# A change to a kernel

A Trainium2 kernel in raw Bass. Each change is traced through the code before it is run; then its result is given, and at the end why.

## The inputs

From the reference program:

~~~python
kernel_name = 'mk_pixart_seq_d4_seqx_r8_2be6e0'
~~~

The reference program's inputs, by name, type and shape:

~~~text
x: float32 [8, 56, 128]
ctx_1024: float32 [8, 1500, 128]
cond_1024: float32 [8, 128]
L0_xcond_Wq: float32 [128, 128]
L0_xcond_bq: float32 [128]
L0_xcond_Wkv: float32 [128, 256]
L0_xcond_bkv: float32 [256]
L0_xcond_Wp: float32 [128, 128]
L0_xcond_bp: float32 [128]
L0_xcond_Wss_q: float32 [128, 256]
L0_xcond_bss_q: float32 [256]
L0_xcond_Wss_kv: float32 [128, 256]
L0_xcond_bss_kv: float32 [256]
L1_xcond_ln_gamma: float32 [128]
L1_xcond_ln_beta: float32 [128]
L1_xcond_Wq: float32 [128, 128]
L1_xcond_Wk: float32 [128, 128]
L1_xcond_Wv: float32 [128, 128]
L1_xcond_router_W: float32 [384, 3]
L1_xcond_router_b: float32 [3]
L1_xcond_e_w1: float32 [3, 384, 256]
L1_xcond_e_b1: float32 [3, 256]
L1_xcond_e_w2: float32 [3, 256, 128]
L1_xcond_e_b2: float32 [3, 128]
L1_xcond_gate_w1: float32 [384, 128]
L1_xcond_gate_b1: float32 [128]
L1_xcond_gate_w2: float32 [128, 128]
L1_xcond_gate_b2: float32 [128]
L1_xcond_out_w: float32 [128, 128]
L1_xcond_out_b: float32 [128]
L2_xcond_W_mod: float32 [128, 768]
L2_xcond_b_mod: float32 [768]
L2_xcond_W_qkv: float32 [128, 384]
L2_xcond_b_qkv: float32 [384]
L2_xcond_W_proj: float32 [128, 128]
L2_xcond_b_proj: float32 [128]
L2_xcond_W_qc: float32 [128, 128]
L2_xcond_b_qc: float32 [128]
L2_xcond_W_kvc: float32 [128, 256]
L2_xcond_b_kvc: float32 [256]
L2_xcond_W_cproj: float32 [128, 128]
L2_xcond_b_cproj: float32 [128]
L2_xcond_W_mlp1: float32 [128, 512]
L2_xcond_b_mlp1: float32 [512]
L2_xcond_W_mlp2: float32 [512, 128]
L2_xcond_b_mlp2: float32 [128]
L3_xcond_adaln_w: float32 [128, 768]
L3_xcond_adaln_b: float32 [768]
L3_xcond_qkv_w: float32 [128, 384]
L3_xcond_qkv_b: float32 [384]
L3_xcond_sa_proj_w: float32 [128, 128]
L3_xcond_sa_proj_b: float32 [128]
L3_xcond_q_w: float32 [128, 128]
L3_xcond_q_b: float32 [128]
L3_xcond_kv_w: float32 [128, 256]
L3_xcond_kv_b: float32 [256]
L3_xcond_ca_proj_w: float32 [128, 128]
L3_xcond_ca_proj_b: float32 [128]
L3_xcond_fc1_w: float32 [128, 512]
L3_xcond_fc1_b: float32 [512]
L3_xcond_fc2_w: float32 [512, 128]
L3_xcond_fc2_b: float32 [128]
~~~

## The kernel

This version passes the check below. Parts that the changes do not touch are left out, as marked.

~~~python
from contextlib import ExitStack
import concourse.bass as bass
import numpy as np
from concourse import mybir
F32 = mybir.dt.float32
BF16 = mybir.dt.bfloat16
ALU = mybir.AluOpType
ACT = mybir.ActivationFunctionType
AX = mybir.AxisListType
B, LQ, D = 8, 56, 128
S = 1500
NH, HD = 16, 8
NT = B * LQ
NC = 12
CK = S // NC
KB = 500
NJ = S // KB
# ... lines 18 to 24 left out
SLOTS = [(0, 0), (0, 1), (0, 2), (1, 0), (1, 1), (2, 0)]
# ... lines 26 to 33 left out
E_N = 3
# ... lines 35 to 65 left out
MOD = {m[0]: n for n, m in enumerate(MODS)}
# ... lines 67 to 81 left out
ANCHORED = [*[("L1_router_W", e, "router_b", e) for e in range(E_N)], ("L1_gate_w1", 0, "L1_gate_b1", 0),
# ... lines 83 to 90 left out
REPLICA = 16 * len(SLOTS)
# ... lines 92 to 99 left out
class Ticks:
    def __init__(self, sem, names):
        assert len(set(names)) == len(names), [n for n in names if names.count(n) > 1]
        self.sem, self.names, self.at = sem, names, 0
    def done(self, ins, name):
        assert self.names[self.at] == name, (self.names[self.at], name)
        self.at += 1
        return ins.then_inc(self.sem, 1)
    def after(self, name):
        return self.names.index(name) + 1
class Periods:
    def __init__(self, sem, steps):
        self.sem, self.names, self.leads = sem, [n for n, _ in steps], [d for _, d in steps]
# ... lines 113 to 119 left out
    def done(self, ins, name):
        i = self.names.index(name)
        assert i >= self.at, name
        step = i + 1 - self.at
        assert self.has[self.leads[i]] and not any(self.has[d] for d in self.leads[self.at:i]), name
        self.at = i + 1
        if not any(self.has[d] for d in self.leads[i + 1:]):
            step += len(self.names) - i - 1
            self.at = len(self.names)
        return ins.then_inc(self.sem, step)
# ... lines 130 to 134 left out
    def after(self, name, n):
        return n * len(self.names) + self.place(name, 0)
def wait_steps(eng, n, *steps):
    last = {}
    for plan, name, d in steps:
        last[plan] = max(last.get(plan, -9999), plan.place(name, d))
# ... lines 141 to 149 left out
def later_periods(body, eng, after_first=None):
# ... lines 151 to 162 left out
def pixart_program(nc, ctx_nat, ctx_T, x_T, cond_T, weights, vectors, identity, out):
    ctx = ExitStack()
    with ctx:
# ... lines 166 to 169 left out
        def sem(name):
            return ctx.enter_context(nc.semaphore(name))
# ... lines 172 to 174 left out
        ident = sb("ident", [D, D])
        cond_sb = sb("cond_sb", [D, B])
# ... lines 177 to 179 left out
        mean_mat = sb("mean_mat", [D, D])
# ... lines 181 to 215 left out
        anchors = sb("anchors", [D, len(ANCHORED), B])
        score_ps = pb("score_ps", [D, 2, 2, 512])
        oacc_ps = pb("oacc_ps", [D, 512])
        ring_ps = pb("ring_ps", [D, RING, 512])
# ... lines 220 to 223 left out
        def vec(name, j=0, half=False):
            at = V_AT[name] + j
            return (vec_half if half else vec_sb)[:, at:at + 1]
# ... lines 227 to 236 left out
        def window(c):
            return D if c < NC - 1 else CK
# ... lines 239 to 242 left out
        def mod(name):
            return mod_sb[:, MOD[name], :].unsqueeze(2).broadcast_to([D, B, LQ])
# ... lines 245 to 248 left out
        minus_half_keys = sb("minus_half_keys", [CK, NC])
        eps_keys = sb("eps_keys", [CK, 2, NC])
        minus_one_keys = sb("minus_one_keys", [CK, NC])
        consts_ready = sem("constants_ready")
        settled = sem("settled")
        ev_t = T(6)
# ... lines 255 to 260 stand in the diff
            return slice(FIRST_ROW + slot, FIRST_ROW + slot + 15 * ROW_STEP + 1, ROW_STEP)
        def load_context(sp, to, n, loaded):
            sp.dma_start(to[0:NAT_SPLIT, :, :], ctx_nat[n, 0:NAT_SPLIT]).then_inc(loaded, 16)
            sp.dma_start(to[NAT_SPLIT:CK, :, :], ctx_nat[n, NAT_SPLIT:CK]).then_inc(loaded, 16)
        def stack_queries(sp, ready, stacked, parts=range(3)):
            for part in parts:
                ready(sp, part)
                for slot, (_, qpart) in enumerate(SLOTS):
                    if qpart == part:
                        sp.dma_start(qstack[slot_rows(slot), 0:PAIRS * B * QB]
                                     .rearrange("r (p k) -> r p k", p=PAIRS),
                                     qpart_sb[:, part, :, :, :].rearrange("r b e q -> r (b e q)"))\
                            .then_inc(stacked, 16)
        def stack_keys(sp, src, part, u, cols, stacked):
            for slot, (kpart, _) in enumerate(SLOTS):
                if kpart == part:
                    sp.dma_start(kstack[slot_rows(slot), u, :, cols], src[:, part, cols])\
                        .then_inc(stacked, 16)
        class Heads:
            def __init__(self, tag, wkey, wval, bkey, bval, hat, modulated=False):
                self.tag, self.wkey, self.wval, self.bkey, self.bval = tag, wkey, wval, bkey, bval
                self.hat, self.modulated = hat, modulated
# ... lines 283 to 326 left out
                for eng, order in self.orders.items():
                    for which in (False, True):
                        steps = [(n, lead(n)) for n in order if context(eng, n) == which]
                        kind = "context" if which else "attention"
                        self.plans[eng, which] = Periods(sem(f"{tag}_{eng}_{kind}_done"), steps) if steps else None
                self.loaded = [sem(f"{tag}_contextT_loaded{u}") for u in range(2)] if not hat else None
                self.nat_loaded = [sem(f"{tag}_context_loaded{u}") for u in range(2)] if hat else None
                self.stacked = [[sem(f"{tag}_keys_stacked{u}_columns{j}") for j in J] for u in range(2)]
# ... lines 335 to 356 left out
            def context_T(self, u):
                return ctxT_sb[:, :] if self.hat else nat_sb[:, u, :, :].rearrange("p c k -> p (c k)")[:, 0:S]
            def at(self, eng, name, d=0):
                return self.plans[eng, self.context(eng, name)], name, d
            def after(self, eng, name, n):
                plan = self.at(eng, name)[0]
                return plan.sem, plan.after(name, n)
            def done(self, eng, ins, name):
                self.at(eng, name)[0].done(ins, name)
# ... lines 366 to 393 left out
            def pe_step(self, pe):
                def emit(name, batch, prev, cur, nxt):
                    n, u, half = batch
                    free = self.ring_read(name) if name in self.bank else []
                    ps = ring_ps[:, self.bank[name], :] if name in self.bank else None
                    if name[0] == "T":
                        wait_steps(pe, n, self.at("pool", f"hat{name[1:]}"), *free)
# ... lines 401 to 404 left out
                    elif name[0] == "K":
                        j = int(name[1:])
                        if self.loaded and j == 0:
                            pe.wait_ge(self.loaded[u], 16 * (half + 1))
                        wait_steps(pe, n, *([self.at("act", f"T{j}")] if self.hat else []), *free)
# ... lines 410 to 423 left out
                    elif name[0] == "M":
                        j, p = (int(t) for t in name[1:].split("."))
                        if p == 0:
                            pe.wait_ge(self.stacked[u][j], REPLICA * (half + 1))
                        if name == self.mm[0]:
                            pe.wait_ge(self.qstacked, REPLICA)
# ... lines 430 to 433 left out
                    elif name[0] == "S":
# ... lines 435 to 438 left out
                        elif prev:
                            need.append(self.at("act", f"E{NC - 2 + c}", -1))
                        wait_steps(pe, n, *need)
                        for p in range(PAIRS):
                            at = (p % 4) * 2 * LQ
                            last = pe.matmul(score_ps[0:window(c), c % 2, p // 4, at:at + 2 * LQ],
                                             kstack[:, u, p, c * CK:c * CK + window(c)],
                                             queries(p, n), start=True, stop=True)
                    elif name[0] == "P":
# ... lines 448 to 451 left out
                        def attend(c, g, tile, at):
                            h0, nh = GROUPS[g]
                            return pe.matmul(oacc_ps[tile * GW:(tile + 1) * GW, at:at + nh * LQ],
                                             val_sb[0:CK, u, c, g * GW:(g + 1) * GW],
                                             prob_sb[0:CK, c % PROBS, h0 * LQ:(h0 + nh) * LQ],
                                             start=(c == 0 and g < 4), stop=(c >= NC - 2), skip_group_check=True)
                        for c in (2 * k, 2 * k + 1):
                            for g in range(4):
                                attend(c, g, g, 0)
                        for c in (2 * k, 2 * k + 1):
# ... lines 462 to 467 stand in the diff
                            pe.transpose(ps[0:LQ, 128 * i:128 * i + D], o_sb[:, i * LQ:(i + 1) * LQ], ident[:, :])
                        for i in (3, 4):
                            at = 384 + 64 * (i - 3)
# ... lines 471 to 476 stand in the diff
                    self.done("pe", last, name)
                return emit
            def act_step(self, act):
                def emit(name, batch, prev, cur, nxt):
                    n, u, half = batch
                    ps = ring_ps[:, self.bank[name], :] if name in self.bank else None
                    if name[0] == "T":
# ... lines 484 to 487 left out
                        if self.modulated:
                            ins = act.activation(dst, src, ACT.Identity,
                                                 bias=mod_sb[:, MOD["L0.shift_kv"], bass.ds(n, 1)],
# ... lines 491 to 493 left out
                    elif name[0] in "kK":
                        j = int(name[-1])
                        cols, src = slice(j * KB, (j + 1) * KB), ring_ps[:, self.bank[f"K{j}"], 0:KB]
                        if name[0] == "k":
                            act.wait_ge(*self.after("pe", f"K{j}", n))
                            if nxt:
                                act.wait_ge(self.stacked[1 - u][j], REPLICA * (half + 1 if u else half))
                                wait_steps(act, n, self.at("pool", f"k2.{j}", -1))
# ... lines 502 to 532 left out
            def dve_step(self, dve):
                def view(base, off, dims):
                    return bass.AP(tensor=base.tensor, offset=base.offset + off, ap=[list(base.ap[0])] + dims)
                def emit(name, batch, prev, cur, nxt):
                    n, u, half = batch
# ... lines 538 to 551 left out
                    elif name == "part1":
                        ins = dve.scalar_tensor_tensor(maxparts[:, :, 1], max1[:, :], -1.0, maxb[:, :],
# ... lines 554 to 567 left out
                    elif name == "norm0":
                        dve.wait_ge(*self.after("dve", "sum1", n))
                        ins = dve.tensor_tensor(view(on_sb[:, :], 0, [[8, 3], [24, 4], [1, 8]]),
                                                view(ps_ot, 0, [[136, 3], [GW, 4], [1, 8]]),
                                                view(osum_r[:, :], 0, [[1, 3], [3, 4], [0, 8]]), ALU.mult)
                    elif name == "norm1":
                        ins = dve.tensor_tensor(view(on_sb[:, :], 96, [[8, 2], [16, 2], [1, 8]]),
# ... lines 575 to 582 left out
            def pool_step(self, pool):
                def emit(name, batch, prev, cur, nxt):
                    n, u, half = batch
                    if name == "deps":
                        if nxt:
                            pool.wait_ge(*self.after("pool", f"hat{NJ - 1}", n - 1))
                        pool.wait_ge(stats_kept, STATS_AT[n] + 1 if self.modulated and isinstance(n, int) else B)
                        settle(pool)
                        ins = pool.tensor_tensor(norm_now[:, 2, :], ctx_mv[:, n, :, 1],
                                                 eps_keys[:, 0 if self.modulated else 1, :], ALU.add)
                    elif name == "dpow":
                        pool.wait_ge(*self.after("pool", "deps", n))
                        ins = pool.tensor_tensor(norm_now[:, 0, :], norm_now[:, 2, :], minus_half_keys[:, :], ALU.pow)
                    elif name == "norm":
                        settle(pool)
                        ins = pool.tensor_tensor(norm_now[:, 1, :], ctx_mv[:, n, :, 0], minus_one_keys[:, :], ALU.mult)
                    elif name[0:3] == "hat":
                        j = int(name[3:])
                        if j == 0:
                            pool.wait_ge(*self.after("pool", "norm", n))
                            pool.wait_ge(self.nat_loaded[u], NAT_DMAS * (half + 1))
                            if nxt:
                                pool.wait_ge(*self.after("pe", f"T{NJ - 1}", n - 1))
# ... lines 606 to 609 left out
                    else:
# ... lines 611 to 613 left out
                        if name[0] == "r":
                            pool.wait_ge(*self.after("act", f"K{j}", n))
                            ins = pool.tensor_tensor(rest, rest, part_sb[:, 0, cols], ALU.subtract)
# ... lines 617 to 620 left out
                        else:
                            pool.wait_ge(*self.after("pool", f"k1.{j}", n))
                            ins = pool.tensor_tensor(part_sb[:, 2, cols], rest, part_sb[:, 1, cols], ALU.subtract)
# ... lines 624 to 627 left out
            def first_context(self, eng, engine, third=None):
                only = None if third is None else lambda name: name[0] in ("T", "kK", "V")[third]
                self.first_part(eng, engine, only, third in (None, 0), third in (None, 2))
            def first_part(self, eng, engine, only, starts=False, ends=False):
                self.run(eng, engine, self.emitter(eng)(engine), None, None, None, (0, 0, 0), only, starts, ends)
            def clear_rows(self, pool, own_scores):
                pool.wait_ge(own_scores, B)
                pool.wait_ge(*self.after("pool", f"k2.{NJ - 1}", 0))
# ... lines 636 to 642 left out
            def load_T(self, sp, n, u):
                sp.dma_start(self.context_T(u), ctx_T[n]).then_inc(self.loaded[u], 16)
            def sync_batch(self, sp, before, this):
                n, u, half = this
                last = isinstance(n, int) and n == B - 1
                if before and not last:
                    if self.hat:
                        sp.wait_ge(*self.after("pool", f"hat{NJ - 1}", before[0]))
                        self.load_nat(sp, n + 1, 1 - u)
                    else:
                        sp.wait_ge(*self.after("pe", f"V{NJ - 1}", before[0]))
                        self.load_T(sp, n + 1, 1 - u)
                for j in range(NJ):
                    if not isinstance(n, int) or n >= 2:
                        sp.wait_ge(*self.after("pe", f"S{(j + 1) * CJ - 1}", n - 2))
                        settle(sp)
                    for part, (eng, name) in enumerate((("act", "k0"), ("pool", "k1"), ("pool", "k2"))):
                        sp.wait_ge(*self.after(eng, f"{name}.{j}", n))
                        stack_keys(sp, part_sb, part, u, slice(j * KB, (j + 1) * KB), self.stacked[u][j])
            def sync_load(self, sp):
                if self.hat:
# ... lines 664 to 675 left out
        class Own:
            def __init__(self, tag, wval, bval):
                self.wval, self.bval = wval, bval
                names = ("values_made", "values_in", "max_scores", "maxima", "max_parts", "shifts_turned", "shifts_in",
                         "scores", "probs", "attended", "sums", "normed", "turned", "finished", "rows_clear",
                         "shifts_placed", "queries_stacked", "keys_stacked")
                self.s = {n: sem(f"{tag}_{n}") for n in names}
            def tensor(self, pe, x_ready, meanwhile, meanwhile_read):
                s = self.s
                x_ready(pe)
                for b in range(B):
                    last = pe.matmul(score_ps[0:LQ, 0, b // 4, (b % 4) * D:(b % 4 + 1) * D], by_batch(xh_t)[:, b, :],
                                     self.wval, start=True, stop=True)
                last.then_inc(s["values_made"], 1)
                meanwhile(0)
                meanwhile(1)
                pe.wait_ge(s["values_in"], 2)
                pe.wait_ge(s["rows_clear"], 1)
                pe.wait_ge(s["queries_stacked"], REPLICA)
                pe.wait_ge(s["keys_stacked"], REPLICA)
                for k in range(B // 2):
                    pe.wait_ge(s["maxima"], k + 1)
                    for i in range(2):
                        n = 2 * k + i
                        for p in range(PAIRS):
# ... lines 701 to 706 stand in the diff
                    .then_inc(s["shifts_turned"], 1)
                def scores(n, r):
                    for p in range(PAIRS):
                        at = (p % 4) * 2 * LQ
                        last = pe.matmul(score_ps[:, r, p // 4, at:at + 2 * LQ], kstack[:, 1, p, n * LQ:n * LQ + D],
                                         queries(p, n), start=True, stop=True)
                    last.then_inc(s["scores"], 1)
                def pair(i, more):
                    pe.wait_ge(s["normed"], i + 1)
                    for r in range(2):
                        pe.wait_ge(s["probs"], 2 * i + r + 1)
                        for h in range(NH):
                            last = pe.matmul(oacc_ps[0:LQ, (r * NH + h) * OW:(r * NH + h + 1) * OW],
# ... lines 720 to 725 left out
                    pe.wait_ge(s["normed"], i + 2)
                    pe.wait_ge(s["finished"], i + 1)
                    for r in range(2):
                        last = pe.transpose(ring_ps[:, 1, r * LQ:(r + 1) * LQ], own_out[:, r, :], ident[0:LQ, 0:LQ])
# ... lines 730 to 735 stand in the diff
                for i in range(B // 2):
                    pair(i, i < B // 2 - 1)
            def scalar(self, act, meanwhile):
                s = self.s
                act.wait_ge(s["values_made"], 1)
                for i in range(2):
                    act.copy(own_val[:, 4 * i:4 * i + 4, :, 0:HD],
                             score_ps[0:LQ, 0, i, :].rearrange("p (b h k) -> p b h k", b=4, k=HD))\
# ... lines 744 to 750 left out
                with act.Fori(0, B // 2) as i:
                    for r in range(2):
                        act.wait_ge(s["scores"], 2 * i + r + 1)
                        act.wait_ge(s["attended"], 2 * i + r + 1)
                        act.activation(prob_sb[0:LQ, r, :].rearrange("p (h q) -> p h q", h=2),
                                       score_ps[0:LQ, r, :, 0:HALF], ACT.Exp).then_inc(s["probs"], 1)
# ... lines 757 to 800 left out
        class Evidence:
            def __init__(self):
                self.pe = Periods(sem("ev_pe_done"), [("PT0", 0), ("PT1", 0), ("S", 1), ("U", 0)])
# ... lines 804 to 806 left out
                self.loaded = [sem(f"ev_contextT_loaded{u}") for u in range(2)]
                self.nat_loaded = [sem(f"ev_context_loaded{u}") for u in range(2)]
                self.bank = {"PT0": 0, "PT1": 1, "U": 2}
            def context_T(self, u):
                return (part_flat if u else ctxT_sb[:, :])[:, 0:S]
            def probs(self, u):
                return (prob_flat if u else key_sb[:, :])[0:LQ, 0:S]
            def scores(self):
                return score_ps[0:LQ, :, :, :].rearrange("p a b c -> p (a b) c")[:, 0:NJ, 0:KB]
            def tensor(self, pe, before):
                P, A, V, G = self.pe, self.act, self.dve, self.pool
                before(pe)
                def body(cur, nxt):
# ... lines 820 to 825 stand in the diff
                            for c in range(6):
                                k0 = (6 * i + c) * CK
                                last = pe.transpose(ring_ps[0:CK, self.bank[f"PT{i}"], c * LQ:(c + 1) * LQ],
                                                    self.probs(u)[:, k0:k0 + CK], ident[0:LQ, 0:LQ])
                            P.done(last, f"PT{i}")
                    if nxt:
                        n, u, half = nxt
                        pe.wait_ge(self.loaded[u], 16 * (half + 1))
                        pe.wait_ge(G.sem, G.after("q", n))
                        for j in range(NJ):
                            last = pe.matmul(self.scores()[:, j, :], xslice[:, u, :],
                                             self.context_T(u)[:, j * KB:(j + 1) * KB], start=True, stop=True)
                        P.done(last, "S")
                    if cur:
                        n, u, half = cur
                        pe.wait_ge(A.sem, A.after("PT1", n))
                        pe.wait_ge(self.nat_loaded[u], NAT_DMAS * (half + 1))
                        for c in range(NC):
                            pe.matmul(ring_ps[:, self.bank["U"], 0:LQ], nat_sb[0:CK, u, c, :],
                                      hat_sb[:, c, 0:LQ], start=(c == 0), stop=(c == NC - 1))
                        P.done(pe.matmul(ring_ps[:, self.bank["U"], 64:64 + LQ], s_rec[:, 0:1].broadcast_to([LQ, D]),
                                         ident[0:LQ, 0:LQ], start=True, stop=True), "U")
                    P.end()
                periods(pe, body)
            def scalar(self, act):
                P, A, V = self.pe, self.act, self.dve
                def body(cur, nxt):
                    A.start(act, {0: cur, 1: nxt})
                    if cur:
                        n, u, half = cur
# ... lines 856 to 859 left out
                    if nxt:
                        n, u, half = nxt
                        act.wait_ge(V.sem, V.after("max", n))
# ... lines 863 to 866 left out
            def vector(self, dve):
                P, A, V = self.pe, self.act, self.dve
                def body(cur, nxt):
                    V.start(dve, {0: cur, 1: nxt})
                    if cur:
                        n, u, half = cur
                        dve.wait_ge(A.sem, A.after("E", n))
                        V.done(dve.reciprocal(s_rec[:, :], s_sum[:, u, :]), "rec")
                    if nxt:
                        n, u, half = nxt
                        dve.wait_ge(P.sem, P.after("S", n))
                        V.done(dve.tensor_reduce(s_max[:, u, :], self.scores(), AX.XY, ALU.max, negate=True), "max")
                    if cur:
                        n, u, half = cur
                        dve.wait_ge(P.sem, P.after("U", n))
                        V.done(dve.tensor_copy(sum_rep[:, :], ring_ps[:, self.bank["U"], 64:64 + LQ]), "rep")
                        dve.wait_ge(V.sem, V.after("rep", n))
                        V.done(dve.tensor_tensor(by_batch(o_t)[:, n, :], ring_ps[:, self.bank["U"], 0:LQ], sum_rep[:, :],
                                                 ALU.mult), "U")
                    V.end()
                periods(dve, body)
            def gpsimd(self, pool, before):
                P, G = self.pe, self.pool
                before(pool)
                def body(cur, nxt):
                    G.start(pool, {0: cur, 1: nxt})
                    if nxt:
                        n, u, half = nxt
                        if cur:
                            pool.wait_ge(P.sem, P.after("S", cur[0]))
                            settle(pool)
                        G.done(pool.tensor_copy(xslice[:, u, :], by_batch(q_t)[:, n, :]), "q")
                    G.end()
# ... lines 900 to 908 stand in the diff
                    n, u, half = cur
                    sp.wait_ge(P.sem, P.after("S", n))
                    sp.dma_start(self.context_T(u), ctx_T[n + 2]).then_inc(self.loaded[u], 16)
# ... lines 912 to 914 left out
        class Dense:
# ... lines 916 to 922 left out
            def ps(self, name):
                return self.banks[self.pe.names.index(name) % len(self.banks)]
            def bank_free(self, pe, name):
                i = self.pe.names.index(name) - len(self.banks)
                if i >= 0:
                    _, reader, step = self.products[i]
                    plan = self.act if reader == "act" else self.dve
                    pe.wait_ge(plan.sem, plan.after(step))
            def product(self, pe, name, pairs, out=None):
                self.bank_free(pe, name)
                for k, (lhsT, rhs) in enumerate(pairs):
                    last = pe.matmul(self.ps(name) if out is None else out, lhsT, rhs, start=(k == 0),
                                     stop=(k == len(pairs) - 1))
                self.pe.done(last, name)
            @staticmethod
            def ln_products(t):
                return [(f"{t}.mean", "dve", f"{t}.xc"), (f"{t}.var", "dve", f"{t}.vs"), (f"{t}.rep", "dve", f"{t}.xh")]
# ... lines 940 to 949 stand in the diff
                    last = pe.matmul(self.ps(f"{t}.var")[0:TOK, c:c + 1], T(6)[:, c * TOK:(c + 1) * TOK],
                                     mean_mat[:, 0:1], start=True, stop=True)
# ... lines 952 to 957 stand in the diff
                    last = pe.matmul(self.ps(f"{t}.rep")[:, c * TOK:(c + 1) * TOK],
                                     tok_rstd[:, c:c + 1].broadcast_to([TOK, D]), ident[0:TOK, 0:TOK],
                                     start=True, stop=True)
                self.pe.done(last, f"{t}.rep")
            def ln_pool(self, pool, t):
                pool.wait_ge(self.dve.sem, self.dve.after(f"{t}.vs"))
                self.pool.done(pool.tensor_tensor(tok_rstd[:, :], tok_var[:, :], minus_half[:, :], ALU.pow), f"{t}.rs")
            def step(self, dve, ins, name):
                self.dve.done(ins, name)
# ... lines 967 to 985 left out
            def to_blocks(self, act, parts=range(3)):
                for part in parts:
                    act.wait_ge(self.dve.sem, self.dve.after(f"q.{'012'[part]}"))
                    for e in range(2):
                        half = slice(64 * e, 64 * e + 64)
                        self.act.done(act.copy(qpart_sb[half, part, :, e, :], by_batch(qsplit_sb[half, part, :])),
# ... lines 992 to 998 left out
        L = Dense
        BLOCKS = [f"b{part}{e}" for part in range(3) for e in range(2)]
        d0 = Dense("d0", [("ln.mean", "dve", "ln.xc"), ("ln.var", "dve", "ln.vs"), ("mods0", "dve", "mods0"),
                          ("ln.rep", "dve", "ln.xh"), ("q", "dve", "q"), ("mods1", "dve", "mods1")],
                   ["tanh", *BLOCKS],
                   ["ln.xc", "ln.sq", "silu", "ln.vs", "half", "fold", "mods0", "scales0", "ln.xh", "m.scaled", "m.shifted",
                    "q", *[f"q.{s}" for s in "0r12"], "mods1", "scales1"],
# ... lines 1006 to 1013 stand in the diff
        def own_products(t):
            return [*L.ln_products(t), (f"{t}.q", "dve", f"{t}.q"), (f"{t}.k", "dve", f"{t}.k")]
        def own_values(t):
            return [*L.ln_values(t), f"{t}.scaled", f"{t}.shifted", f"{t}.q", *[f"q.{s}" for s in "0r12"], f"{t}.k", *[f"k.{s}" for s in "0r12"]]
        d2 = Dense("d2", [("ev", "dve", "ev"), *[(f"l{e}", "dve", f"l{e}") for e in range(E_N)],
# ... lines 1019 to 1021 left out
                          ("out", "dve", "outg"), *own_products("own")],
                   ["gt", *[f"p{e}" for e in range(E_N)], "gt2", *[f"t{e}{r}" for e, r in H], *BLOCKS],
                   ["ev", *[f"l{e}" for e in range(E_N)], "m01", "m", *[f"d{e}" for e in range(E_N)],
                    "gu", "gh", "s01", "s", "r", *[f"p{e}" for e in range(E_N)], "g",
                    *[f"u{e}{r}" for e, r in H], *[f"h{e}{r}" for e, r in H],
                    "o0", "r0", "o1", "r1", "a1", "o2", "r2", "a2", "outg", "x", *own_values("own")])
        att_own = {"L2": Own("own2", w("L2_W_qkv", 0, 256, 128), vec("L2_b_qkv", 2)),
                   "L3": Own("own3", w("L3_qkv_w", 0, 256, 128), vec("L3_qkv_b", 2))}
        att_ctx = {"L2": Heads("att2", w("L2_W_kvc", 0, 0, 128), w("L2_W_kvc", 0, 128, 128), vec("L2_b_kvc", 0),
                               vec("L2_b_kvc", 1), hat=True),
                   "L3": Heads("att3", w("L3_kv_w", 0, 0, 128), w("L3_kv_w", 0, 128, 128), vec("L3_kv_b", 0),
                               vec("L3_kv_b", 1), hat=False)}
        NAMES = {"L2": dict(qkv="L2_W_qkv", qkv_b="L2_b_qkv", proj="L2_W_proj", proj_b="L2_b_proj", q="L2_W_qc",
                            q_b="L2_b_qc", cproj="L2_W_cproj", cproj_b="L2_b_cproj", w1="L2_W_mlp1", b1="L2_b_mlp1",
                            w2="L2_W_mlp2", b2="L2_b_mlp2"),
                 "L3": dict(qkv="L3_qkv_w", qkv_b="L3_qkv_b", proj="L3_sa_proj_w", proj_b="L3_sa_proj_b", q="L3_q_w",
                            q_b="L3_q_b", cproj="L3_ca_proj_w", cproj_b="L3_ca_proj_b", w1="L3_fc1_w", b1="L3_fc1_b",
                            w2="L3_fc2_w", b2="L3_fc2_b")}
        d_mid = {l: Dense(f"dm{l}", [("proj", "dve", "y"), *L.ln_products("ln"), ("q", "dve", "q")], BLOCKS,
                          ["y", "y.gated", "y.x", *L.ln_values("ln"), "q", *[f"q.{s}" for s in "0r12"]]) for l in ("L2", "L3")}
        J4 = range(4)
        def end_part(l, follow):
            return Dense(f"de{l}", [("proj", "dve", "x"), *L.ln_products("ln"), *[(f"u{j}", "dve", f"u{j}") for j in J4],
                                    ("y", "dve", "y"), *(own_products("own") if follow else [])],
                         [*[f"sq{j}" for j in J4], *[f"t{j}" for j in J4], *(BLOCKS if follow else [])],
                         ["x", *L.ln_values("ln"), "m.scaled", "m.shifted",
                          *[f"{s}{j}" for s in ("u", "in", "h") for j in J4],
# ... lines 1049 to 1055 stand in the diff
        def own_dve(d, dve, l):
            d.ln_dve(dve, "own", 1e-6)
            d.modulate(dve, f"{l}.scale_a", f"{l}.shift_a", "own")
            dve.wait_ge(d.pe.sem, d.pe.after("own.q"))
            d.step(dve, dve.tensor_scalar(q_t, d.ps("own.q"), vec(NAMES[l]["qkv_b"], 0), HD ** -0.5, ALU.add, ALU.mult),
                   "own.q")
            d.split(dve, q_t, [qsplit_sb[:, i, :] for i in range(3)], "q")
            dve.wait_ge(d.pe.sem, d.pe.after("own.k"))
            d.step(dve, dve.tensor_scalar(k_t, d.ps("own.k"), vec(NAMES[l]["qkv_b"], 1), None, ALU.add), "own.k")
            d.split(dve, k_t, [kpart_sb[:, i, :] for i in range(3)], "k")
        def anchored(k, c):
            name, block, _, _ = ANCHORED[k]
            if name == "L1_router_W":
                return w(name, c, block, 1).broadcast_to([D, D])
            if name == "L1_gate_w1":
                return w(name, c)
            return w(name, 3 * block[0] + c, block[1] * D, D)
        def anchor(k):
            return anchors[:, k, :].unsqueeze(2).broadcast_to([D, B, LQ])
# ... lines 1075 to 1080 left out
        def ready(d, name):
            return lambda eng, part="": eng.wait_ge(d.dve.sem, d.dve.after(f"{name}{part}"))
        def queries_ready(d):
            return lambda eng, part: eng.wait_ge(d.act.sem, d.act.after(f"b{part}1"))
        a0, a2, a3 = att0, att_ctx["L2"], att_ctx["L3"]
        own2, own3 = att_own["L2"], att_own["L3"]
# ... lines 1087 to 1093 left out
        stats_done = sem("statistics_done")
        stats_kept = sem("statistics_kept")
        STATS_AT = {n: n for n in range(B)}
        def stats_buffer(n):
# ... lines 1098 to 1103 stand in the diff
        loaded_wm = sem("modulation_weights_loaded")
        loaded_w1 = sem("other_weights_loaded")
        loaded_w3 = sem("last_weights_loaded")
        loaded_x = sem("tokens_loaded")
# ... lines 1108 to 1110 left out
        def _(sp):
            sp.dma_start(x_t, x_T).then_inc(loaded_x, 16)
            a0.load_nat(sp, 0, 0)
            sp.wait_ge(loaded_early, 32)
            a0.load_nat(sp, 1, 1)
# ... lines 1116 to 1119 left out
            a0.sync_batch(sp, None, (0, 0, 0))
            sp.wait_ge(stats_done, STATS_AT[2] + 1)
            load_context(sp, stats_buffer(7), 7, stats_loaded[7])
            sp.wait_ge(keys_cleared, 3)
            a0.sync_later(sp)
# ... lines 1125 to 1131 stand in the diff
            own2.sync(sp, queries_ready(d2), ready(d2, "k."), ready(d2, "own.xc"))
            sp.dma_start(w_sb[:, w1:w1 + L3_COLS], weights[:, W_L3:W_L3 + L3_COLS]).then_inc(loaded_w3, 16)
            own2.sync_shifts(sp)
            a2.sync_batch(sp, None, (0, 0, 0))
            stack_queries(sp, queries_ready(d_mid["L2"]), a2.qstacked)
            a2.sync_later(sp)
            sp.wait_ge(*a2.after("pe", f"S{NC - 1}", B - 1))
            a3.sync_load(sp)
            own3.sync(sp, queries_ready(d_end["L2"]), ready(d_end["L2"], "k."), lambda eng: None)
            own3.sync_shifts(sp)
            a3.sync_batch(sp, None, (0, 0, 0))
            stack_queries(sp, queries_ready(d_mid["L3"]), a3.qstacked)
            a3.sync_later(sp)
# ... lines 1145 to 1149 left out
        def _(pool):
            pool.memset(mean_mat[:, :], 1.0 / D).then_inc(consts_ready, 1)
# ... lines 1152 to 1162 left out
            pool.sem_inc(a0.rows_clear, 1)
# ... lines 1164 to 1168 left out
            own2.gpsimd(pool, lambda eng: eng.wait_ge(*last_output(evi)),
# ... lines 1170 to 1175 left out
            own3.gpsimd(pool, lambda eng: eng.wait_ge(*a2.after("pe", f"S{NC - 1}", B - 1)),
                        lambda eng: eng.wait_ge(*a2.after("pool", f"k2.{NJ - 1}", B - 1)))
            for t in ("ln", "own"):
                d_end["L2"].ln_pool(pool, t)
            a3.first_context("pool", pool)
            a3.clear_rows(pool, own3.s["scores"])
            d_mid["L3"].ln_pool(pool, "ln")
            a3.later("pool", pool)
            d_end["L3"].ln_pool(pool, "ln")
        @block.tensor
        def _(pe):
            pe.wait_ge(consts_ready, CONSTS)
            d = d0
            def modulations(which, step):
                for i, (_, name, _, j) in enumerate(MODS[which]):
                    last = pe.matmul(d0.ps(step)[:, i * B:(i + 1) * B], w(name, 0, j * D, D), cond_silu[:, :],
                                     start=True, stop=True)
                d0.pe.done(last, step)
            def first_modulations():
                pe.wait_ge(loaded_w0, 16)
                pe.wait_ge(d0.dve.sem, d0.dve.after("silu"))
# ... lines 1197 to 1203 stand in the diff
            a0.first_context("pe", pe, 1)
            pe.wait_ge(loaded_wm, 16)
            d.bank_free(pe, "mods1")
            modulations(MODS_LATER, "mods1")
# ... lines 1208 to 1271 stand in the diff
            d = d0
            w0, w1 = W_AT["L2_W_mod"][0], W_AT["L1_Wq"][0]
            act.dma_start(cond_sb[:, :], cond_T).then_inc(loaded_cond, 16)
            act.dma_start(vec_sb[:, :], vectors).then_inc(loaded_early, 16)
            act.dma_start(ident[:, :], identity).then_inc(loaded_early, 16)
            act.dma_start(w_sb[:, 0:w0], weights[:, 0:w0]).then_inc(loaded_w0, 16)
            act.wait_ge(loaded_cond, 16)
            d.act.done(act.activation(cond_t[:, :], cond_sb[:, :], ACT.Tanh, scale=0.5), "tanh")
            act.dma_start(w_sb[:, w0:w1], weights[:, w0:w1]).then_inc(loaded_wm, 16)
            act.wait_ge(consts_ready, CONSTS)
            def fill(to, source, scale):
                return act.activation(to, source.broadcast_to([to.shape[0], to.shape[1]]), ACT.Copy, scale=scale)
            fill(qstack[:, :].bitcast(F32), mean_mat[:, 0:1], 0.0).then_inc(queries_cleared, 1)
            fill(qpart_sb[:, :, :, :, :].rearrange("p a b e q -> p (a b e q)").bitcast(F32), mean_mat[:, 0:1], 0.0)\
# ... lines 1286 to 1290 left out
            a0.first_context("act", act, 0)
# ... lines 1292 to 1297 left out
            fill(key_stack(1), mean_mat[:, 0:1], 0.0).then_inc(keys_cleared, 1)
# ... lines 1299 to 1331 left out
        def _(dve):
# ... lines 1333 to 1338 left out
            def statistics(n):
                k = STATS_AT[n]
                if n < 2:
                    dve.wait_ge(a0.nat_loaded[n], NAT_DMAS)
# ... lines 1343 to 1367 left out
            def after_variances():
                dve.wait_ge(loaded_early, 32)
                d.step(dve, dve.tensor_scalar(vec_half[:, :], vec_sb[:, :], 0.5, None, ALU.mult), "half")
                d.step(dve, dve.tensor_tensor(fold_sb[:, :], ident[:, 0:64], ident[:, 64:D], ALU.add), "fold")
# ... lines 1372 to 1374 left out
            d.ln_dve(dve, "ln", 1e-5, after_sums, after_variances)
            d.modulate(dve, "L0.scale_q", "L0.shift_q", "m")
            dve.wait_ge(d.pe.sem, d.pe.after("q"))
            d.step(dve, dve.tensor_scalar(q_t, d.ps("q"), vec("L0_bq"), HD ** -0.5, ALU.add, ALU.mult), "q")
# ... lines 1379 to 1383 left out
            a0.later("dve", dve, lambda: [statistics(n) for n in (5, 6, 7)])
            d = d1
            dve.wait_ge(d.pe.sem, d.pe.after("proj"))
            d.step(dve, dve.scalar_tensor_tensor(x_t, d.ps("proj"), vec("L0_bp"), x_t, ALU.add, ALU.add), "x")
            d.ln_dve(dve, "ln", 1e-5)
            d.step(dve, dve.tensor_scalar(xh_t, xh_t, vec("L1_ln_gamma"), vec("L1_ln_beta"), ALU.mult, ALU.add), "nx")
            dve.wait_ge(d.pe.sem, d.pe.after("q"))
# ... lines 1391 to 1399 stand in the diff
            d = d2
            dve.wait_ge(d.pe.sem, d.pe.after("ev"))
            d.step(dve, dve.tensor_copy(ev_t, d.ps("ev")), "ev")
            for e in range(E_N):
# ... lines 1404 to 1439 left out
            for l in ("L2", "L3"):
                d, nm = d_mid[l], NAMES[l]
                dve.wait_ge(d.pe.sem, d.pe.after("proj"))
                d.step(dve, dve.tensor_scalar(T(8), d.ps("proj"), vec(nm["proj_b"]), None, ALU.add), "y")
# ... lines 1444 to 1450 left out
                dve.wait_ge(d.pe.sem, d.pe.after("proj"))
                d.step(dve, dve.scalar_tensor_tensor(x_t, d.ps("proj"), vec(nm["cproj_b"]), x_t, ALU.add, ALU.add), "x")
# ... lines 1453 to 1501 left out
~~~

## The check

Each version is built for the chip and then run in the instruction-level simulator with its race detector on. The run must end, and the outputs must be finite and agree with the reference within bounds. A version can fail by a data race, a semaphore race, a deadlock, NaN or inf, wrong values, a read of memory that it has not written, or a refusal by the build. The simulator fills memory that was never written with NaN and refuses most reads of bytes that still belong to an earlier tile. The race detector takes semaphore waits and drains, with what follows from them, as order. Queue order serves between TensorE's matmuls and transposes, except in the row-tile case below; on another engine it does not order a compute instruction's write after an earlier compute instruction's read, whatever the distance. It also counts as data races, when nothing orders them, two engines on one PSUM bank and 32-partition quadrant, reads included; two matmuls from different row tiles of one tiling mode into one bank and quadrant; and two Pool instructions in which different Q7 cores both read or both write the same 16 partitions, the cores being counted from each operand's start partition. A wait on an engine's compute instruction covers its earlier compute instructions. Most reads of SBUF or PSUM bytes last written under another tensor's name are refused, padding included.

## Change 1, to the kernel above

~~~diff
--- before.py
+++ after.py
@@ -255,6 +255,12 @@
         logit = (q_t, k_t, o_t)
         hidden = [T(9), T(10), T(11), T(13), scratch(0), scratch(1)]
         curve = [T(8), T(14), scratch(2), scratch(3), scratch(4), scratch(5)]
+        busy_lhs = mean_mat[:, :].bitcast(BF16)[:, 0:D]
+        busy_rhs = ident[:, :].bitcast(BF16).unsqueeze(1).broadcast_to([D, 2, 2 * D])
+        def keep_busy(pe, count, out=None):
+            out = oacc_ps[:, :] if out is None else out
+            for _ in range(count):
+                pe.matmul(out.rearrange("p (a k) -> p a k", a=2), busy_lhs, busy_rhs, start=True, stop=True)
         def settle(eng):
             eng.sem_inc(settled, 1)
         def slot_rows(slot):
@@ -462,6 +468,8 @@
                             for g in (4, 5):
                                 last = attend(c, g, 2 * (c % 2) + g - 4, 3 * LQ)
                     elif name == "OT":
+                        if not cur:
+                            keep_busy(pe, 2, score_ps[:, 0, 0, :])
                         wait_steps(pe, n, self.at("dve", "O"), *free)
                         settle(pe)
                         for i in range(3):
@@ -471,6 +479,8 @@
                             last = pe.matmul(ps[0:LQ, at:at + 64], o_sb[:, i * LQ:(i + 1) * LQ], fold_sb[:, :],
                                              start=True, stop=True)
                     elif name == "OTT":
+                        if not cur:
+                            keep_busy(pe, 4)
                         wait_steps(pe, n, self.at("dve", "norm1"), *free)
                         settle(pe)
                         last = pe.transpose(ps[:, 0:LQ], on_sb[:, :], ident[0:LQ, 0:LQ])
@@ -701,6 +711,7 @@
                             last = pe.matmul(score_ps[:, k % 2, i, p * LQ:(p + 1) * LQ], queries(p, n, D),
                                              kstack[:, 1, p, n * LQ:(n + 1) * LQ], start=True, stop=True)
                     last.then_inc(s["max_scores"], 1)
+                keep_busy(pe, 8)
                 pe.wait_ge(s["max_parts"], 1)
                 meanwhile_read(1)
                 pe.transpose(ring_ps[:, 0, 0:D], own_maxparts[:, :, :, :].rearrange("r t p b -> r (t p b)"), ident[:, :])\
@@ -730,6 +741,7 @@
                     last.then_inc(s["turned"], 1)
                 pe.wait_ge(s["shifts_in"], 1)
                 meanwhile(2)
+                keep_busy(pe, 3)
                 pe.wait_ge(s["shifts_placed"], 16)
                 for r in range(2):
                     scores(r, r)
@@ -820,6 +832,7 @@
                     P.start(pe, {0: cur, 1: nxt})
                     if cur:
                         n, u, half = cur
+                        keep_busy(pe, 6)
                         pe.wait_ge(V.sem, V.after("rec", n))
                         settle(pe)
                         for i in range(2):
@@ -900,9 +913,15 @@
                 periods(pool, body)
             def sync(self, sp):
                 P = self.pe
+                sp.wait_ge(*a0.after("pool", f"hat{NJ - 1}", B - 1))
                 for u in range(2):
-                    sp.dma_start(self.context_T(u), ctx_T[u]).then_inc(self.loaded[u], 16)
                     load_context(sp, nat_sb[:, u, :, :], u, self.nat_loaded[u])
+                sp.wait_ge(*a0.after("pe", f"V{NJ - 1}", B - 1))
+                sp.dma_start(self.context_T(0), ctx_T[0]).then_inc(self.loaded[0], 16)
+                for j in range(NJ):
+                    sp.wait_ge(a0.stacked[1][j], REPLICA * (B // 2))
+                sp.wait_ge(*a0.after("pool", f"k2.{NJ - 1}", B - 1))
+                sp.dma_start(self.context_T(1), ctx_T[1]).then_inc(self.loaded[1], 16)
                 def body(cur, nxt):
                     if not cur or isinstance(cur[0], int) and cur[0] >= B - 2:
                         return
@@ -940,10 +959,15 @@
             @staticmethod
             def ln_values(t):
                 return [f"{t}.xc", f"{t}.sq", f"{t}.vs", f"{t}.xh"]
-            def ln_pe(self, pe, t, x_ready, after_var=None):
+            def ln_pe(self, pe, t, x_ready, after_mean=None, after_var=None, waits=0):
+                keep_busy(pe, waits)
                 if x_ready:
                     pe.wait_ge(self.dve.sem, self.dve.after(x_ready))
                 self.product(pe, f"{t}.mean", [(mean_mat[:, :], x_t)])
+                if after_mean:
+                    after_mean()
+                else:
+                    keep_busy(pe, 5)
                 pe.wait_ge(self.dve.sem, self.dve.after(f"{t}.sq"))
                 self.bank_free(pe, f"{t}.var")
                 for c in range(4):
@@ -952,6 +976,8 @@
                 self.pe.done(last, f"{t}.var")
                 if after_var:
                     after_var()
+                else:
+                    keep_busy(pe, 5)
                 pe.wait_ge(self.pool.sem, self.pool.after(f"{t}.rs"))
                 self.bank_free(pe, f"{t}.rep")
                 for c in range(4):
@@ -1006,8 +1032,7 @@
                    [score_ps[:, a, b, 0:NT] for a in range(2) for b in range(2)])
         att0 = Heads("att0", w("L0_Wkv", 0, 0, 128), w("L0_Wkv", 0, 128, 128), vec("L0_bkv", 0), vec("L0_bkv", 1),
                      hat=True, modulated=True)
-        d1 = Dense("d1", [("proj", "dve", "x"), *L.ln_products("ln"), ("q", "dve", "q"), ("qk", "dve", "qk"),
-                         ("anchors", "dve", "anchors")],
+        d1 = Dense("d1", [("proj", "dve", "x"), *L.ln_products("ln"), ("q", "dve", "q"), ("qk", "dve", "qk")],
                    [], ["x", *L.ln_values("ln"), "nx", "q", "qk", "anchors"])
         evi = Evidence()
         H = [(e, r) for e in range(E_N) for r in range(2)]
@@ -1049,7 +1074,8 @@
                           "y", "y.gated", "y.x", *(own_values("own") if follow else [])])
         d_end = {"L2": end_part("L2", True), "L3": end_part("L3", False)}
         def own_pe(d, pe, l, x_ready):
-            d.ln_pe(pe, "own", x_ready)
+            d.ln_pe(pe, "own", x_ready, waits=6)
+            keep_busy(pe, 8)
             pe.wait_ge(d.dve.sem, d.dve.after("own.shifted"))
             d.product(pe, "own.q", [(w(NAMES[l]["qkv"], 0, 0, 128), xh_t)])
             d.product(pe, "own.k", [(w(NAMES[l]["qkv"], 0, 128, 128), xh_t)])
@@ -1098,6 +1124,7 @@
             at = W_AT["L1_Wq"][0] + (n - 2) % 5 * NC * D
             spare = tok[0:CK, 7:11, :].rearrange("p a k -> p (a k)")[:, 0:NC * D] if n == 6 else                 w_sb[0:CK, at:at + NC * D]
             return spare.rearrange("p (c k) -> p c k", k=D)
+        anchors_made = sem("anchor_products_made")
         loaded_cond = sem("condition_loaded")
         loaded_early = sem("constants_loaded")
         loaded_w0 = sem("first_weights_loaded")
@@ -1125,7 +1152,6 @@
             w1 = W_AT["L1_Wq"][0]
             sp.wait_ge(stats_kept, B)
             sp.dma_start(w_sb[:, w1:W_L3], weights[:, w1:W_L3]).then_inc(loaded_w1, 16)
-            sp.wait_ge(*a0.after("pe", f"S{NC - 1}", B - 1))
             evi.sync(sp)
             sp.wait_ge(*last_output(evi))
             a2.sync_load(sp)
@@ -1197,7 +1223,8 @@
                 modulations(MODS_L0, "mods0")
                 pe.wait_ge(loaded_early, 32)
             pe.wait_ge(loaded_x, 16)
-            d.ln_pe(pe, "ln", None, first_modulations)
+            d.ln_pe(pe, "ln", None, lambda: None, first_modulations)
+            keep_busy(pe, 8)
             pe.wait_ge(d.dve.sem, d.dve.after("m.shifted"))
             d.product(pe, "q", [(w("L0_Wq"), xh_t)])
             a0.first_context("pe", pe, 0)
@@ -1208,64 +1235,79 @@
             a0.first_context("pe", pe, 2)
             a0.later("pe", pe)
             d = d1
+            def anchor_products(ks):
+                for k in ks:
+                    last = pe.matmul(score_ps[:, 1, 1, k * B:(k + 1) * B], anchored(k, 2), cond_sb[:, :], start=True,
+                                     stop=True)
+                last.then_inc(anchors_made, 1)
+            half = len(ANCHORED) // 2
+            keep_busy(pe, 1)
             pe.wait_ge(*last_output(att0))
             pe.wait_ge(loaded_w1, 16)
             d.product(pe, "proj", [(w("L0_Wp"), o_t)])
-            d.ln_pe(pe, "ln", "x")
+            d.ln_pe(pe, "ln", "x", lambda: anchor_products(range(half)),
+                    lambda: anchor_products(range(half, len(ANCHORED))), waits=3)
+            keep_busy(pe, 4)
             pe.wait_ge(d.dve.sem, d.dve.after("nx"))
             d.product(pe, "q", [(w("L1_Wq"), xh_t)])
+            keep_busy(pe, 2)
             pe.wait_ge(d.dve.sem, d.dve.after("q"))
             d.product(pe, "qk", [(w("L1_WkT"), k_t)])
-            pe.wait_ge(d.dve.sem, d.dve.after("ln.xh"))
-            for k in range(len(ANCHORED)):
-                last = pe.matmul(d.ps("anchors")[:, k * B:(k + 1) * B], anchored(k, 2), cond_sb[:, :], start=True,
-                                 stop=True)
-            d.pe.done(last, "anchors")
+            keep_busy(pe, 4)
             evi.tensor(pe, lambda eng: eng.wait_ge(d1.dve.sem, d1.dve.after("qk")))
             d = d2
+            keep_busy(pe, 2)
             pe.wait_ge(*last_output(evi))
             d.product(pe, "ev", [(w("L1_Wv"), o_t)])
+            keep_busy(pe, 2)
             pe.wait_ge(d.dve.sem, d.dve.after("ev"))
             combined = (xh_t, ev_t)
             for e in range(E_N):
                 d.product(pe, f"l{e}", [(anchored(e, c), combined[c]) for c in range(2)])
             d.product(pe, "g1", [(anchored(E_N, c), combined[c]) for c in range(2)])
+            keep_busy(pe, 16)
             pe.wait_ge(d.dve.sem, d.dve.after("gh"))
             d.product(pe, "g2", [(w("L1_gate_w2"), T(8))])
             for e, r in H:
                 d.product(pe, f"u{e}{r}", [(anchored(E_N + 1 + 2 * e + r, c), combined[c]) for c in range(2)])
             for e in range(E_N):
+                keep_busy(pe, 0 if e else 12)
                 pe.wait_ge(d.dve.sem, d.dve.after(f"h{e}1"))
                 d.product(pe, f"o{e}", [(w("L1_e_w2", 2 * e + r), hidden[2 * e + r]) for r in range(2)])
+            keep_busy(pe, 10)
             pe.wait_ge(d.dve.sem, d.dve.after("a2"))
             d.product(pe, "out", [(w("L1_out_w"), T(14))])
             own_pe(d, pe, "L2", "x")
-            pe.wait_ge(d.dve.sem, d.dve.after("own.k"))
-            own2.tensor(pe, ready(d2, "own.k"), lambda i: a2.first_context("pe", pe, i),
+            own2.tensor(pe, lambda eng: None, lambda i: a2.first_context("pe", pe, i),
                         lambda i: pe.wait_ge(*a2.after("act", ("T2", "K2", "V2")[i], 0)))
             for l in ("L2", "L3"):
                 d, nm = d_mid[l], NAMES[l]
+                keep_busy(pe, 2)
                 pe.wait_ge(*last_output(att_own[l]))
                 d.product(pe, "proj", [(w(nm["proj"]), o_t)])
-                d.ln_pe(pe, "ln", "y.x")
+                d.ln_pe(pe, "ln", "y.x", waits=8)
+                keep_busy(pe, 2)
                 pe.wait_ge(d.dve.sem, d.dve.after("ln.xh"))
                 d.product(pe, "q", [(w(nm["q"]), xh_t)])
+                keep_busy(pe, 2)
                 pe.wait_ge(d.dve.sem, d.dve.after("q"))
                 att_ctx[l].later("pe", pe)
                 d = d_end[l]
+                keep_busy(pe, 1)
                 pe.wait_ge(*last_output(att_ctx[l]))
                 d.product(pe, "proj", [(w(nm["cproj"]), o_t)])
-                d.ln_pe(pe, "ln", "x")
+                d.ln_pe(pe, "ln", "x", waits=3)
+                keep_busy(pe, 8)
                 pe.wait_ge(d.dve.sem, d.dve.after("m.shifted"))
                 for j in J4:
                     d.product(pe, f"u{j}", [(w(nm["w1"], 0, j * D, D), xh_t)])
+                keep_busy(pe, 20)
                 pe.wait_ge(d.dve.sem, d.dve.after("h3"))
                 d.product(pe, "y", [(w(nm["w2"], j), T(8 + j)) for j in J4])
                 if l == "L2":
                     pe.wait_ge(loaded_w3, 16)
                     own_pe(d, pe, "L3", "y.x")
-                    pe.wait_ge(d.dve.sem, d.dve.after("own.k"))
-                    own3.tensor(pe, ready(d, "own.k"), lambda i: a3.first_context("pe", pe, i),
+                    own3.tensor(pe, lambda eng: None, lambda i: a3.first_context("pe", pe, i),
                                 lambda i: i and pe.wait_ge(*a3.after("act", ("", "K2", "V2")[i], 0)))
         @block.scalar
         def _(act):
@@ -1391,9 +1433,9 @@
             d.step(dve, dve.tensor_copy(k_t, d.ps("q")), "q")
             dve.wait_ge(d.pe.sem, d.pe.after("qk"))
             d.step(dve, dve.tensor_scalar(q_t, d.ps("qk"), D ** -0.5, None, ALU.mult), "qk")
-            dve.wait_ge(d.pe.sem, d.pe.after("anchors"))
+            dve.wait_ge(anchors_made, 2)
             for k, (_, _, bias, j) in enumerate(ANCHORED):
-                last = dve.tensor_scalar(anchors[:, k, :], d.ps("anchors")[:, k * B:(k + 1) * B], vec(bias, j), None,
+                last = dve.tensor_scalar(anchors[:, k, :], score_ps[:, 1, 1, k * B:(k + 1) * B], vec(bias, j), None,
                                          ALU.add)
             d.step(dve, last, "anchors")
             evi.vector(dve)
~~~

### Trace

1. Hunks in order.
 - `keep_busy`: bf16 matmuls from `mean_mat` and `ident` into `oacc_ps` or a given bank.
 - `OT`: two into `score_ps[:, 0, 0, :]` when `not cur`. `OTT`: four into `oacc_ps`.
 - `Own.tensor`: 8 after the maxima scores, 3 before `shifts_placed`.
 - `Evidence.tensor`: 6 per batch.
 - `Evidence.sync`: new waits on hat2, V2, `stacked[1][j]`, k2.2; DMA order changed. The `S{NC - 1}` wait before `evi.sync` is dropped.
 - `ln_pe`: new `after_mean` and `waits` parameters, filler.
 - `d1`: product "anchors" dropped from the list.
 - `own_pe`: filler.
 - New semaphore `anchors_made`.
 - d0: new arguments, filler.
 - PE main: anchors into `score_ps[:, 1, 1]`, two `own.k` waits dropped, filler.
 - DVE: waits `anchors_made` 2 and reads `score_ps[:, 1, 1]`.

2. Is the filler matmul legal? `mean_mat` [128,128] fp32 becomes 256 bf16 columns, of which 128 are stationary. `ident` becomes [128,256], broadcast to [128,2,256], so 512 moving columns. The output is 512 fp32, one 2 KiB bank, viewed as [128,2,256]. The Trainium skill's limit of one bank per matmul holds. The values are bf16 halves of 1/128, 1.0 and 0: finite.

3. Are both operands written before the first filler? PE starts with `pe.wait_ge(consts_ready, CONSTS)` for `mean_mat`. For d0, `waits=0`, `after_mean` is `lambda: None`, and `after_var` is `first_modulations`, whose last line is `pe.wait_ge(loaded_early, 32)`. The two increments of that semaphore are `vec_sb` and `ident`. The first `keep_busy(pe, 8)` stands after it, so `ident` has landed.

4. Which banks do Dense products use? The constructor's lines are left out. `score_ps` has 4 banks and `oacc_ps` 1, which leaves at most 3 for the ring. The old anchors product was index 6 of d1 and is now placed in `score_ps[:, 1, 1]`. A default list of three ring banks and then four score banks would put index 6 there, and would leave `oacc_ps` out. This is an inference, to be tested against the other hunks.

5. Can filler in `oacc_ps` destroy live data? In a Heads object the accumulator is read by DVE "O". `OT` waits for "O" before `OTT` fills `oacc_ps`, while the filler in `OT` itself, issued before that wait, goes to `score_ps[:, 0, 0]` instead. In Own, the fillers stand before the first `pair`; after the last pair PE has waited `normed` i+2, so the d_mid filler comes after the read. Evidence uses only score and ring banks. Later attention starts with `start=(c == 0 and g < 4)` per quadrant, so bits left set are cleared again. No live accumulator is touched in the printed lines.

6. Does the `OT` filler hit scores still being read? With `not cur` no new S follows. Bank (0,0) was last filled by chunk 10, read by ACT E10. P5 multiplies the probabilities of chunks 10 and 11, so PE must have waited for their exponentials, although that line is left out. P5 must come before `OT` on PE because "O" needs it.

7. `Evidence.sync`, natural context. `nat_sb` is read by the Pool hats, and for batches 0 and 1 by the DVE statistics. SP has `sp.wait_ge(stats_kept, B)` and then hat2 of batch 7, which covers the earlier hats. The same hat condition guards `load_nat` in `sync_batch`. PE takes its transposes from the hats' output, after `at("pool", "hat..")`. The reload is ordered.

8. `ctxT_sb` reload. Its readers are PE K and V. `a0.sync_later` has already made SP wait for k0, k1, k2 of batch 7, each after a PE K step. The new V2 wait covers V0 and V1. Both kinds of reader are finished.

9. `part_flat` reload, context 1. The readers are the stacking DMAs and Pool's rest and k2. Batch 7 has u=1, half=3; PE's own wait is `REPLICA * (half + 1)` = 96·4 = 384, and the new wait is `REPLICA * (B // 2)` = 96·4 = 384, the full total, so all DMAs have landed. For batch 6, u=0: ACT waits `stacked[1 - u][j]` before rewriting, and SP waited for that later k0. Pool's k2.2 is waited directly. Nothing later in SP is needed by those waits, so no cycle arises.

10. What else did the dropped S11 wait protect? `key_sb` and `prob_flat` are written by ACT only after DVE max, after PE S, and PE reaches evidence only after `last_output(att0)`. The chain closes this one.

11. Anchors. Bank (1,1) last held att0's odd chunks; chunk 11 was consumed before P5, and PE has waited `last_output(att0)`. Weights: `loaded_w1` is waited before "proj". There are 3+1+6=10 entries, 80 columns, split 5 and 5, giving two increments; DVE waits for 2. Could evidence S overwrite them before DVE reads? `scores()` takes `[:, 0:NJ, 0:KB]`, three banks: (0,0), (0,1), (1,0). Bank (1,1) is spared. The next writers come after `last_output(evi)`, which follows the anchor reads on DVE. If d1's products 0 to 5 use the order in step 4, none reaches (1,1).

12. The dropped `own.k` waits are the sharpest suspicion: may PE overwrite a bank DVE is still reading? `Own.tensor` at once writes `score_ps[0:LQ, 0, ..]`, and `meanwhile` writes ring banks. d2's products: ev, 3 l, g1, g2, 6 u, 3 o, out make 16, then mean 16, var 17, rep 18, q 19, k 20. With seven banks, q and k are 5 and 6: (1,0) and (1,1). d_end L2: proj, 3 ln, 4 u, y make 9, then mean 9, var 10, rep 11, q 12, k 13: again 5 and 6. Neither bank is hit by values or by the ring.

13. When are (1,0) and (1,1) next written? By the maxima scores with k%2=1. PE first waits `keys_stacked`, whose DMAs SP issues after `ready(d, "k.")`, and the `k.` splits follow the `own.k` read on DVE. So DVE's reads are ordered before it. Banks 3 and 4 hold var and rep, read before `own.shifted`, which `own_pe` waits for. `xh_t` for the values is the same operand that wait covers. Had the default banks been ring only, a3's K0 would race; step 4's index fit speaks against that.

14. Signatures: `ln_pe(self, pe, t, x_ready, after_mean, after_var, waits)`; d0 and d1 pass both callables in order, the others pass `waits=` by keyword. "anchors" stays in d1's DVE names, so `d.step` finds it. Evidence filler sits between steps and adds no increment.

15. Weighing: no fault found. The riskiest access is the early write of values and ring banks without the `own.k` wait. It closes by the bank indices 5 and 6 and by `pe.wait_ge(s["keys_stacked"], REPLICA)`, subject to the unseen default bank list. The forecast is a pass.

Verdict before the run: it passes the check (chance of passing: 85 in 100).

### Result

The version failed with a data race.

~~~text
PsumBankConflict: PSUM bank conflict (core 0): PE WRITE(ring_ps) and the earlier DVE READ(ring_ps) both use PSUM bank 6, partitions 0-31, and nothing orders them: the earlier instruction is DVE instruction #590 and engine PE is only synchronized with DVE instructions through #589.
Prior Instruction I-13050 : DVE TensorScalarPtr wait:S[d2_pe_done]>=20 out=[dt.float32@tok_set+1344:[[4928, 128], [1, 448]]] in=[dt.float32@ring_ps_set+512:[[1536, 128], [1, 448]], dt.float32@vec_sb_set+34:[[63, 128], [1, 1]], 0.3535533905932738] op0=AluOpType.add reverse0=False op1=AluOpType.mult reverse1=False apply_transpose=False is_tensor_scalar_addr=False is_scalar_tensor_tensor=False is_tensor_tensor_scan=False negate_second_output=False  update:S[d2_dve_done]++1
Current Instruction I-4888 :  PE Matmult wait:S[att2_pool_context_done]>=5 out=[dt.float32@ring_ps_set+512:[[1536, 128], [1, 125]]] in=[dt.float32@ident_set:[[128, 125], [1, 125]], dt.float32@hat_sb_set+512:[[1536, 125], [1, 128]]] start_tensor_calc=True stop_tensor_calc=True is_transpose=True tile_size=(128, 128) tile_position=(0, 0) 
~~~

## Trying a fix

The PE write is an att2 transpose into ring_ps+512, slot 1; the unordered DVE read is #590, waiting d2_pe_done>=20. Counting d2's products, the twentieth, index 19, is own.q. 19 modulo 3 is 1, so the default banks are likely the three ring banks, not step 4's seven; own.k would take slot 2. own_pe waits only for own.shifted, and meanwhile(0) writes the ring before any keys_stacked wait. Dropping the own.k wait while also passing `lambda eng: None` as x_ready set this off. The L3 call has the same slip: d_end indices 12 and 13 give slots 0 and 1. A repair can make PE wait for own.k, which follows own.q on DVE, before the ring is reused. Giving x_ready back does so at both calls without restoring the duplicate wait.

~~~diff
--- before.py
+++ after.py
@@ -1279,5 +1279,5 @@
             d.product(pe, "out", [(w("L1_out_w"), T(14))])
             own_pe(d, pe, "L2", "x")
-            own2.tensor(pe, lambda eng: None, lambda i: a2.first_context("pe", pe, i),
+            own2.tensor(pe, ready(d2, "own.k"), lambda i: a2.first_context("pe", pe, i),
                         lambda i: pe.wait_ge(*a2.after("act", ("T2", "K2", "V2")[i], 0)))
             for l in ("L2", "L3"):
@@ -1308,5 +1308,5 @@
                     pe.wait_ge(loaded_w3, 16)
                     own_pe(d, pe, "L3", "y.x")
-                    own3.tensor(pe, lambda eng: None, lambda i: a3.first_context("pe", pe, i),
+                    own3.tensor(pe, ready(d, "own.k"), lambda i: a3.first_context("pe", pe, i),
                                 lambda i: i and pe.wait_ge(*a3.after("act", ("", "K2", "V2")[i], 0)))
         @block.scalar
~~~

Each x_ready wait stands before the values and both ring-writing meanwhile calls, and covers the q and k reads on DVE. PE has already issued both products, so no cycle or changed count arises; the kernel before the change had the same wait. The remaining risk is a later fault hidden by this one, in the filler's accumulator writes or the reordered evidence loads. Their printed orders hold, so a pass is likely. Chance of passing: 88 in 100.

The patched version passed the check.

The run confirms order at both calls, though neither was tested alone or on a chip. It cures the fault but over-orders: the values write score banks only, yet wait too, so their early start is given up. `x_ready(pe)` could stand after `values_made`. The three-bank list rests on left-out lines. "waits only for own.shifted" is false: `ln_pe` also waits, as for `own.sq`. "both ring-writing meanwhile calls" omits `meanwhile(2)`. `a3` has no T for `meanwhile(0)`.

## Why change 1 failed

The rule is the check's and the PSUM page's of the Trainium skill: two engines on one bank and quadrant need a wait. Before the change each of the two calls had two `own.k` waits, one as its own line and one passed as `x_ready`; either alone supplied the order, and the change removed both. By that page the hardware does not arbitrate, so a chip would be harmed where the two overlap, by a collision error and wrong data, or where PE comes first, by q being overwritten. Whether timing makes them meet was not run.

The trace in hindsight. Step 12 went wrong, on the guess of step 4: "A default list of three ring banks and then four score banks". One coincidence, index 6 falling in `score_ps[:, 1, 1]`, was taken as evidence. A new buffer chosen by the change says nothing about the old bank. The printed code pointed the other way: only `d0`'s constructor is seen with `[score_ps[:, a, b, 0:NT] ...]`, while `d1` and `d2` pass no banks; a special list for `d0`, whose products run beside `first_context` in the ring, suggests a ring default.

Step 1 undercounts with "two `own.k` waits dropped": besides the two `pe.wait_ge` lines, the diff replaces `ready(d2, "own.k")` and `ready(d, "own.k")` by `lambda eng: None`. The index counts 19 and 20 were right; the modulus was wrong. Step 13's "Banks 3 and 4 hold var and rep" falls with it: in d2 they are ring banks 2 and 0. `keys_stacked` comes after `meanwhile(0)`, too late. Step 13 did name the danger, but for `a3`'s K0; `a2`'s early transposes meet it first. Step 15 rests on both errors where it closes the access "by the bank indices 5 and 6" and by `keys_stacked`.

To carry over. When a change deletes a wait that guarded the read of a product, work out that product's bank under each plausible bank list and find the next PE writer of it. A conditional danger in a removed wait should not be closed on an inferred list.
